# A change to a kernel

A Trainium2 kernel in raw Bass. Each change is traced through the code before it is run; then its result is given, and at the end why.

## The inputs

From the reference program:

~~~python
kernel_name = 'mk_adaln_d1_jaxref_r4_9b2dc8'
~~~

The reference program's inputs, by name, type and shape:

~~~text
L0_attn_x: float32 [4, 512, 512]
L0_attn_ln1_g: float32 [512]
L0_attn_ln1_b: float32 [512]
L0_attn_ln2_g: float32 [512]
L0_attn_ln2_b: float32 [512]
L0_attn_tm_decay: float32 [512]
L0_attn_tm_first: float32 [512]
L0_attn_tm_mk: float32 [1, 1, 512]
L0_attn_tm_mv: float32 [1, 1, 512]
L0_attn_tm_mr: float32 [1, 1, 512]
L0_attn_Wk: float32 [512, 512]
L0_attn_Wv: float32 [512, 512]
L0_attn_Wr: float32 [512, 512]
L0_attn_Wo: float32 [512, 512]
L0_attn_cm_mk: float32 [1, 1, 512]
L0_attn_cm_mr: float32 [1, 1, 512]
L0_attn_Wkey: float32 [2048, 512]
L0_attn_Wval: float32 [512, 2048]
L0_attn_Wcr: float32 [512, 512]
L0_ffn_Wsh_up: float32 [2, 512, 256]
L0_ffn_Wsh_down: float32 [2, 256, 512]
L0_ffn_Wrt_up: float32 [16, 512, 256]
L0_ffn_Wrt_down: float32 [16, 256, 512]
L0_ffn_W_router: float32 [512, 16]
L0_c: float32 [4, 512]
L0_wmod: float32 [512, 3072]
~~~

## The kernel

This version passes the check below. Parts that the changes do not touch are left out, as marked.

~~~python
from contextlib import ExitStack
import concourse.bass as bass
from concourse import mybir
F32 = mybir.dt.float32
F32R = mybir.dt.float32r
BF16 = mybir.dt.bfloat16
I32 = mybir.dt.int32
ALU = mybir.AluOpType
ACT = mybir.ActivationFunctionType
AX = mybir.AxisListType
P = 128
H = 512
KT = H // P
NB = 4
T = 512
TT = T // P
NT = NB * TT
F = 4 * H
MF = F // P
EPS = 1e-5
UNIT = KT * H
HALF = UNIT // 2
NE = 16
NS = NB * T * 2 // P + NE
FULL = NB * T * 2 // P
NSX = NS + 4
RING = 7
BASE = 2
PRE = RING - BASE
AHEAD = 2
NH5 = 6
NG = 5
NSILU = 4
UNIT_SLOT = [0, 1, 2, 3, 7, 4, 5, 6]
# ... lines 35 to 37 left out
    def __init__(self, sem, step=1):
        self.sem, self.step, self.n = sem, step, 0
    def up(self, ins):
        self.n += 1
        ins.then_inc(self.sem, self.step)
        return self.n
def adaln_block(nc, x_d, c_d, wmod_d, vecs_d, wtm_d, wcm_d, wrt_d, wex_d, out_d):
    top = ExitStack()
    with top:
        def sem(name):
            return top.enter_context(nc.semaphore(name))
        def sbuf(stack, name, shape, dt=F32):
            return stack.enter_context(nc.sbuf_tensor(name, shape, dt))
        def psum(stack, name, shape, dt=F32):
            return stack.enter_context(nc.psum_tensor(name, shape, dt))
        mod_s = nc.dram_tensor("mod_s", (6, NB, H), F32).ap()
        h0_s = nc.dram_tensor("h0_s", (NT, P, H), F32).ap()
        x2_s = nc.dram_tensor("x2_s", (NT, P, H), F32).ap()
        x4_s = nc.dram_tensor("x4_s", (NT, P, H), F32).ap()
        h5_s = nc.dram_tensor("h5_s", (NT, P, H), F32).ap()
        h5T_s = nc.dram_tensor("h5T_s", (NB, P, KT, T), F32).ap()
        base_s = nc.dram_tensor("base_s", (NT, P, H), F32).ap()
        xs_s = nc.dram_tensor("xs_s", (NSX * P, H), F32).ap()
        ys_s = nc.dram_tensor("ys_s", (NSX * P, H), F32).ap()
        sr_s = nc.dram_tensor("sr_s", (NT, P, H), F32).ap()
        xk2_s = nc.dram_tensor("xk2_s", (NB, KT, P, T), F32).ap()
# ... lines 64 to 149 left out
        h5l = sbuf(ph3, "h5l", [P, NH5, H])
        lg = sbuf(ph3, "lg", [P, NT, NE])
        pr = sbuf(ph3, "pr", [P, NT, NE])
        oh = sbuf(ph3, "oh", [P, 2, NT, NE])
        tmp = sbuf(ph3, "tmp", [P, NT, NE])
# ... lines 155 to 246 left out
        s_basest = [sem("s_basest0"), sem("s_basest1")]
        s_sub = sem("s_sub")
        s_exp = sem("s_exp")
        s_cho = sem("s_cho")
        s_pf = sem("s_pf")
# ... lines 252 to 315 left out
        block = top.enter_context(nc.Block())
        def mm3(pe, out, lhs, rhs, first, last):
            pe.matmul(out, lhs[0], rhs[0], start=first, stop=False)
            pe.matmul(out, lhs[0], rhs[1], start=False, stop=False)
            return pe.matmul(out, lhs[1], rhs[0], start=False, stop=last)
        w_of = {"K": wkv_w[:, 0], "V": wkv_w[:, 1], "R": wro_w[:, 0], "O": wro_w[:, 1], "S": wro_w[:, 2]}
        w_load_order = ["K", "V", "R", "O", "S"]
# ... lines 323 to 331 left out
        def xk_stored(n):
            return 16 * sum(1 for i in range(n) if i % 2 == (n - 1) % 2 and raw_order[i // KT][0] == "X")
        def cm_half(n):
            n -= 10
            return wcm_d[n // 2, :, (n % 2) * HALF:(n % 2 + 1) * HALF]
        def ex_half(n):
            n -= 26
            return wex_d[n // 2, :, (n % 2) * HALF:(n % 2 + 1) * HALF]
        def h5l_uses(i):
            return len(range(i, NT, NH5))
        def ring_slot(e):
            return (BASE + e) % RING
        def ex_free():
            last = (NB - 1) * MF
            return [(s_kk, last + 4), (s_kv, last + 4), (s_kk, last + 8), (s_kv, last + 8),
                    (s_kv, last + 12), (s_kk, last + 16), (s_kv, last + 16)]
        def cm_unit(u):
            return cm_w[:, UNIT_SLOT[u]]
        def cm_free():
            return [mm_count("K", NB - 1, 3), mm_count("V", NB - 1, 3), mm_count("R", NB - 1, 3),
                    mm_count("O", NB - 1, 3), mm_count("O", NB - 1, 3)] + 3 * [mm_count("S", NB - 1, 3)]
        def raw_count(s, b, k):
            return raw_order.index((s, b)) * KT + k + 1
        def split_count(s, b, k):
            return split_order.index((s, b)) * KT + k + 1
        def hn_count(kind, b, j):
            return turns.index((kind, b)) * TT + j + 1
        def hT_count(kind, b):
            return (turns.index((kind, b)) + 1) * TT
        def stage_index(s, b):
            return order1.index((s, b))
        def mm_count(s, b, j):
            return order1.index((s, b)) * 4 + j + 1
        def mix_slot(s, b):
            return split_order.index((s, b)) % 2
        def bank_free(eng, s, b, j):
            i = stage_index(s, b)
            if i == 0:
                return
            s0, b0 = order1[i - 1]
            eng.wait_ge(used_by[s0], b0 * 4 + j + 1)
        @block.sync
        def _(sp):
# ... lines 375 to 380 left out
            def load_x(b, tiles=range(TT)):
                for j in tiles:
                    t = b * TT + j
                    if b:
                        sp.wait_ge(s_h0st[j], 16 * b)
                        sp.wait_ge(s_hn, hn_count(1, b - 1, j))
                    sp.dma_start(xb[:, j], x_d[t]).then_inc(s_x[j], 16)
            def load_bc(b):
                if b == 0:
                    sp.wait_ge(s_modst, 32)
                else:
                    sp.wait_ge(s_h0, TT * b)
                sp.dma_start(ca_bc[:, :], mod_s[1, b:b + 1, :].partition_broadcast(P)).then_inc(s_bc, 16)
                sp.dma_start(sa_bc[:, :], mod_s[0, b:b + 1, :].partition_broadcast(P)).then_inc(s_bc, 16)
            def load_half(n, src):
                if n >= 2:
                    sp.wait_ge(s_whi, n - 1)
                    sp.wait_ge(s_wlo, n - 1)
                sp.dma_start(stage[:, n % 2], src).then_inc(s_stage[n % 2], 16)
# ... lines 400 to 409 left out
            def load_tm(n):
                load_half(n, wtm_d[n // 2, :, (n % 2) * HALF:(n % 2 + 1) * HALF])
            load_tm(0)
            load_tm(1)
# ... lines 414 to 421 left out
            def store_h0(b, tiles=range(TT)):
                for j in tiles:
                    t = b * TT + j
                    sp.wait_ge(s_h0, t + 1)
                    sp.dma_start(h0_s[t], xb[:, j]).then_inc(s_h0st[j], 16)
# ... lines 427 to 433 left out
            def store_x2(b, tiles):
                for j in tiles:
                    t = b * TT + j
                    sp.wait_ge(s_x2, t + 1)
                    sp.dma_start(x2_s[t], x2b[:, j]).then_inc(s_x2st[j], 16)
            def store_xk(b):
                for k in range(KT):
                    n = b * KT + k
                    sp.wait_ge(s_raw, raw_count("X", b, k))
                    sp.dma_start(xk2_s[b, k], raw[:, (raw_count("X", b, k) - 1) % 2]).then_inc(
                        s_xkst[(raw_count("X", b, k) - 1) % 2], 16)
            def load_xk(b, tiles=range(KT)):
                for k in tiles:
                    n = b * KT + k
                    if n >= 2:
                        sp.wait_ge(s_xklo, n - 1)
                    sp.dma_start(xkr[:, n % 2], xk2_s[b, k]).then_inc(s_xkr[n % 2], 16)
            def store_sr(b, tiles=range(TT)):
                for j in tiles:
                    t = b * TT + j
                    sp.wait_ge(s_sr, t + 1)
                    sp.dma_start(sr_s[t], srb[:, t % 2]).then_inc(s_srst[t % 2], 16)
# ... lines 456 to 464 left out
            for b in range(NB):
# ... lines 466 to 482 left out
                if b == NB - 1:
                    load_half(10, cm_half(10))
                    load_half(11, cm_half(11))
                store_x2(b, [0])
                load_h0(b, [2])
                store_x2(b, [1])
                load_h0(b, [3])
                store_x2(b, [2, 3])
            load_half(12, cm_half(12))
            load_half(13, cm_half(13))
            for n in range(2):
                sp.wait_ge(s_xkst[n], xk_stored((len(raw_order) - 1) * KT - 1 + n))
# ... lines 495 to 498 left out
            store_sr(NB - 1, [0, 1])
            load_half(14, cm_half(14))
            load_half(15, cm_half(15))
            store_sr(NB - 1, [2, 3])
            for n in range(16, 26):
                load_half(n, cm_half(n))
            for j in range(TT):
                sp.wait_ge(s_x2st[j], 16 * NB)
# ... lines 507 to 512 left out
            def load_bc2(b):
                if b:
                    sp.wait_ge(s_h5, TT * b)
                for i, m in enumerate((2, 4, 3)):
                    sp.dma_start(bc2[:, i], mod_s[m, b:b + 1, :].partition_broadcast(P)).then_inc(s_bc2, 16)
# ... lines 518 to 531 left out
            def store_tile(t):
                sp.wait_ge(s_x4, t + 1)
                sp.dma_start(x4_s[t], x4b[:, t % TT]).then_inc(s_x4st[t % 2], 16)
                load_tile(t + 2)
                sp.wait_ge(s_h5, t + 1)
                sp.dma_start(h5_s[t], h5b[:, t % 2]).then_inc(s_h5st[t % 2], 16)
            def store_h5T(t):
                sp.wait_ge(s_h5T, t + 1)
                j = t % TT
                sp.dma_start(h5T_s[t // TT, :, :, j * P:(j + 1) * P], h5T[:, t % 2]).then_inc(s_h5Tst[t % 2], 16)
            def load_h5r(n):
                b, k = divmod(n, KT)
                if n == 0:
                    sp.wait_ge(s_xklo, NB * KT)
                if k == 0:
                    for i in range(2):
                        sp.wait_ge(s_h5Tst[i], 32 * (b + 1))
                if n >= 2:
                    sp.wait_ge(s_htlo, n - 1)
                sp.dma_start(h5r[:, n % 2], h5T_s[b, :, k, :]).then_inc(s_h5r[n % 2], 16)
            load_bc2(0)
            load_sr(0)
            load_tile(0)
            load_tile(1)
            for b in range(NB):
                if b == NB - 1:
                    for n in range(26, 36):
                        if n == 34:
                            load_h5r(0)
                            load_h5r(1)
                        load_half(n, ex_half(n))
                    load_h5r(2)
                    load_h5r(3)
                if b + 1 < NB:
                    load_xk(b + 1)
                clear_slots(b)
                if b == NB - 1:
                    load_h5r(KT)
                for j in range(TT):
                    t = b * TT + j
                    store_tile(t)
                    if b == NB - 1:
                        for n in {0: (5,), 1: (6, 7)}.get(j, ()):
                            load_h5r(n)
                    if t >= 1:
                        store_h5T(t - 1)
                if b + 1 < NB:
                    load_bc2(b + 1)
                    load_sr(b + 1)
            for i in range(2):
                sp.wait_ge(s_x4st[i], 16 * NT // 2)
            sp.wait_ge(s_h5, NT)
            def load_gb(b):
                if b:
                    sp.wait_ge(s_gsh, b * TT)
                sp.dma_start(gb_bc[:, :], mod_s[5, b:b + 1, :].partition_broadcast(P)).then_inc(s_gb, 16)
            def load_x4(t):
                if t >= 2:
                    sp.wait_ge(s_base, t - 1)
                sp.dma_start(x4l[:, t % 2], x4_s[t]).then_inc(s_x4l[t % 2], 16)
            def store_base(t):
                sp.wait_ge(s_base, t + 1)
                sp.dma_start(base_s[t], yb[:, t % 2]).then_inc(s_basest[t % 2], 16)
            def load_h5l(t):
                if t >= NH5:
                    sp.wait_ge(s_scat[t % NH5], 32 * (t // NH5))
                sp.dma_start(h5l[:, t % NH5], h5_s[t]).then_inc(s_h5l[t % NH5], 16)
            load_gb(0)
            load_x4(0)
            load_x4(1)
            store_h5T(NT - 1)
            for i in range(2):
                sp.wait_ge(s_h5st[i], 16 * NT // 2)
            for n in (36, 37):
                load_half(n, ex_half(n))
            for t in range(4):
                load_h5l(t)
            for t in range(NT):
                store_base(t)
                if t + 2 < NT:
                    load_x4(t + 2)
                if t % TT == TT - 2 and t + 2 < NT:
                    load_gb(t // TT + 1)
                for n in {2: (4, 5), 6: (6, 7), 7: (8, 9), 8: (10, 11), 9: (12, 13), 10: (14, 15)}.get(t, ()):
                    load_h5l(n)
                for n in {0: (8, 9), 1: (10, 11), 4: (12,), 5: (13,), 6: (14,), 7: (15,)}.get(t, ()):
                    load_h5r(n)
                if t in (1, 2):
                    load_half(37 + t, ex_half(37 + t))
            for i in range(NH5):
                sp.wait_ge(s_scat[i], 32 * h5l_uses(i))
            sp.wait_ge(s_dn, NT)
            sp.wait_ge(s_zero, 16 * (2 * NSX - FULL))
            def rows(a, q):
                return a.rearrange("(s p) h -> s p h", p=P)[bass.ds(q, 1)].rearrange("s p h -> (s p) h")
            def load_xs(q, par, wait=None):
                if wait is not None:
                    sp.wait_ge(s_tx, wait)
                sp.dma_start(xsb[:, par], rows(xs_s, q)).then_inc(s_xs[par], 16)
            def store_y(q, par, count):
                sp.wait_ge(s_y4, count)
                sp.dma_start(rows(ys_s, q), ysb[:, par]).then_inc(s_yst[par], 16)
            load_xs(0, 0)
            load_xs(1, 1)
            load_xs(2, 0, 1)
            load_xs(3, 1, 2)
            pairs = sp.value_load(tend[0:1, NE:NE + 1], min_val=NE // 2, max_val=NS // 2)
            with sp.Fori(0, pairs) as i:
                load_xs(i * 2 + 4, 0, i * 2 + 3)
                store_y(i * 2, 0, i * 2 + 1 + AHEAD)
                load_xs(i * 2 + 5, 1, i * 2 + 4)
                store_y(i * 2 + 1, 1, i * 2 + 2 + AHEAD)
            store_y(pairs * 2, 0, pairs * 2 + 1 + AHEAD)
            sp.wait_ge(s_yst[0], pairs * 16 + 32)
            sp.sem_inc(s_end, 1)
            sp.wait_ge(s_yst[1], pairs * 16 + 16)
            sp.sem_inc(s_end, 1)
            for t in range(NT):
                sp.wait_ge(s_o4, t + 1)
                sp.dma_start(out_d[t], g1b[:, t % NG]).then_inc(s_out[t % NG], 16)
            for i in range(NG):
                sp.wait_ge(s_out[i], 16 * (NB + len(range(i, NT, NG))))
        @block.tensor
        def _(pe):
            def modulation(i):
                pe.wait_ge(s_wmod[i], 16)
                for k in range(KT):
                    mm = pe.matmul(mm_ps[i % 4][0:NB, :], cT[:, k, :], wmod[:, i, k, :],
                                   start=k == 0, stop=k == KT - 1)
                mm.then_inc(s_modps, 1)
            def turn(kind, b, tiles=range(TT)):
                for j in tiles:
                    n = hn_count(kind, b, j)
                    pe.wait_ge(s_hn, n)
                    if n > 2:
                        pe.wait_ge(s_hT, n - 2)
                    for k in range(KT):
                        mm = pe.transpose(tp_ps[(n - 1) % 2][:, k, :], hn[:, (n - 1) % 2, k * P:(k + 1) * P],
                                          ident[:, :])
                    mm.then_inc(s_tp, 1)
            def channels_out(s, b, tiles=range(KT)):
                m_ = mix[:, mix_slot(s, b)]
                if b == 0:
                    n = 2 * (w_load_order.index(s) + 1)
                    pe.wait_ge(s_whi, n)
                    pe.wait_ge(s_wlo, n)
                for m in tiles:
                    bank_free(pe, s, b, m)
                    for k in range(KT):
                        if m == 0:
                            pe.wait_ge(s_mhi, split_count(s, b, k))
                            pe.wait_ge(s_mlo, split_count(s, b, k))
                        w = [w_of[s][:, i, k, m * P:(m + 1) * P] for i in range(2)]
                        mm = mm3(pe, mm_ps[m][:, :], w, [m_[:, i, k, :] for i in range(2)],
                                 k == 0, k == KT - 1)
                    mm.then_inc(s_mm, 1)
            def tokens_out(s, b, tiles=range(TT)):
                if b == 0:
                    n = 2 * (w_load_order.index(s) + 1)
# ... lines 691 to 784 left out
            def turn5(t):
                pe.wait_ge(s_h5, t + 1)
                if t:
                    pe.wait_ge(s_h5T, t)
                for k in range(KT):
                    mm = pe.transpose(t5_ps[:, k, :], h5b[:, t % 2, k * P:(k + 1) * P], ident[:, :])
                mm.then_inc(s_t5, 1)
            def router(t):
                pe.wait_ge(s_h5T, t + 1)
                for k in range(KT):
                    mm = pe.matmul(rt_ps[:, t, :], h5T[:, t % 2, k, :], wrt[:, k, :], start=k == 0, stop=k == KT - 1)
                mm.then_inc(s_rt, 1)
            for g in range(NB * MF + 2):
                b, m = divmod(g, MF)
                if m == 0 and b:
                    value(g - 2)
                if g < NB * MF:
                    key(g)
                if g >= 2 and m:
                    value(g - 2)
                if b and 4 <= m < 4 + TT:
                    turn5((b - 1) * TT + m - 4)
                if b and 5 <= m < 5 + TT:
                    router((b - 1) * TT + m - 5)
            def shared_up(b, tiles=range(KT)):
                for m in tiles:
                    n = b * KT + m
                    if n >= 2:
                        pe.wait_ge(s_midlo, n - 1)
                    else:
                        pe.wait_ge(s_silo, NB * MF)
                    if n == 0:
                        pe.wait_ge(s_whi, 28)
                        pe.wait_ge(s_wlo, 28)
                    for k in range(KT):
                        if m == 0:
                            pe.wait_ge(s_hthi, b * KT + k + 1)
                            pe.wait_ge(s_htlo, b * KT + k + 1)
                        w = [ex_w[:, 0, i, k * H + m * P:k * H + (m + 1) * P] for i in range(2)]
                        mm = mm3(pe, up_ps[n % 2][:, :], w, [ht[:, i, k, :] for i in range(2)], k == 0, k == KT - 1)
                    mm.then_inc(s_up, 1)
            def shared_down(b, tiles=range(TT)):
                if b == 0 and 0 in tiles:
                    pe.wait_ge(s_whi, 30)
                    pe.wait_ge(s_wlo, 30)
                for j in tiles:
                    t = b * TT + j
                    if t >= 3:
                        pe.wait_ge(s_gsh, t - 2)
                    else:
                        pe.wait_ge(s_kvr, NT)
                    for k in range(KT):
                        if j == 0:
                            pe.wait_ge(s_midhi, b * KT + k + 1)
                            pe.wait_ge(s_midlo, b * KT + k + 1)
                        a = [mid[:, b % 2, i, k, j * P:(j + 1) * P] for i in range(2)]
                        w = [ex_w[:, 1, i, k * H:(k + 1) * H] for i in range(2)]
                        mm = mm3(pe, dn_ps[t % 3][:, :], a, w, k == 0, k == KT - 1)
                    mm.then_inc(s_dn, 1)
            def prefix_sums():
                pe.wait_ge(s_cho, 1)
                pe.wait_ge(s_con, 12)
                c = chosen[:, :, :].rearrange("p t e -> p (t e)")
                pe.matmul(pf_ps[:, 0].rearrange("p t e -> p (t e)"), upper[:, :], c, start=True, stop=True)
                pe.matmul(pf_ps[:, 1].rearrange("p t e -> p (t e)"), onesb[:, :].to_broadcast([P, P]), c, start=True, stop=True)\
                    .then_inc(s_pf, 1)
            last = NT - TT
            shared_up(0)
            turn5(last)
            shared_down(0, [0])
            turn5(last + 1)
            router(last)
            shared_down(0, [1])
            turn5(last + 2)
            router(last + 1)
            shared_down(0, [2])
            shared_up(1, [0])
            turn5(last + 3)
            router(last + 2)
            shared_up(1, [1])
            shared_up(1, [2, 3])
            router(last + 3)
            shared_down(0, [3])
            shared_down(1, [0, 1, 2])
            prefix_sums()
            shared_down(1, [3])
            shared_up(2)
            shared_down(2)
            shared_up(3)
            shared_down(3)
            pe.wait_ge(s_pos, 2)
            pe.wait_ge(s_gsh, NT)
            def turn_x(q, par, xs_count, free_count):
                pe.wait_ge(s_xs[par], xs_count)
                if free_count is not None:
                    pe.wait_ge(s_txhi, free_count)
                    pe.wait_ge(s_txlo, free_count)
                for k in range(KT):
                    mm = pe.transpose(xs_ps[par][:, k, :], xsb[:, par, k * P:(k + 1) * P], ident[:, :])
                mm.then_inc(s_tx, 1)
            def expert_of(q):
                both = pe.value_load(tab[0:1, 0, bass.ds(q, 1)], min_val=0, max_val=8 * NE - 1)
                return both, nc.s_assert_within(
                    both & 7, 0, RING - 1, skip_runtime_bounds_check_because="the low bits are (.. mod RING)")
            def up(word, r, par, count, free_count):
                pe.wait_ge(s_exr, word + 1)
                pe.wait_ge(s_txhi, count)
                pe.wait_ge(s_txlo, count)
                if free_count is not None:
                    pe.wait_ge(s_g4, free_count)
                for k in range(KT):
                    a = [xsT[:, par, i, k, :] for i in range(2)]
                    w = [ex_w[:, bass.ds(r, 1), i, k * (H // 2):(k + 1) * (H // 2)].rearrange("p a c -> p (a c)")
                         for i in range(2)]
                    mm = mm3(pe, up4_ps[par][:, 0:H // 2], a, w, k == 0, k == KT - 1)
                mm.then_inc(s_u4, 1)
            def turn_m(q, par, count, free_count):
                pe.wait_ge(s_g4, count)
                if free_count is not None:
                    pe.wait_ge(s_tmhi, free_count)
                    pe.wait_ge(s_tmlo, free_count)
                for k in range(2):
                    mm = pe.transpose(tm_ps[:, k, :], mb[:, par, k * P:(k + 1) * P], ident[:, :])
                mm.then_inc(s_tm, 1)
            def down(r, par, count, free_count):
                pe.wait_ge(s_tmhi, count)
                pe.wait_ge(s_tmlo, count)
                pe.wait_ge(s_y4, free_count)
                for k in range(2):
                    a = [mbT[:, par, i, k, :] for i in range(2)]
                    w = [ex_w[:, bass.ds(r, 1), i, HALF + k * H:HALF + (k + 1) * H].rearrange("p a c -> p (a c)")
                         for i in range(2)]
                    mm = mm3(pe, dn4_ps[par][:, :], a, w, k == 0, k == 1)
                mm.then_inc(s_d4, 1)
            turn_x(0, 0, 16, None)
            first = expert_of(0)
            up(*first, 0, 1, None)
            turn_x(1, 1, 16, None)
            turn_m(0, 0, 1, None)
            pairs = pe.value_load(tend[0:1, NE:NE + 1], min_val=NE // 2, max_val=NS // 2)
            with pe.Fori(0, pairs) as i:
                e1, r1 = expert_of(i * 2 + 1)
                up(e1, r1, 1, i * 2 + 2, i * 2 + 1)
                turn_x(i * 2 + 2, 0, i * 16 + 32, i * 2 + 1)
                _, r0 = expert_of(i * 2)
                down(r0, 0, i * 2 + 1, i * 2 + 1)
                turn_m(i * 2 + 1, 1, i * 2 + 2, i * 2 + 1)
                e2, r2 = expert_of(i * 2 + 2)
                up(e2, r2, 0, i * 2 + 3, i * 2 + 2)
                turn_x(i * 2 + 3, 1, i * 16 + 32, i * 2 + 2)
                down(r1, 1, i * 2 + 2, i * 2 + 2)
                turn_m(i * 2 + 2, 0, i * 2 + 3, i * 2 + 2)
            _, r = expert_of(pairs * 2)
            down(r, 0, pairs * 2 + 1, pairs * 2 + 1)
        @block.vector
        def _(dve):
            own = Count(s_dve)
            def done(ins):
                dve.wait_ge(s_dve, own.up(ins))
# ... lines 944 to 954 left out
            def first_norm_a(b, j):
                t = b * TT + j
                dve.wait_ge(s_x[j], 16 * (b + 1))
                variance(xb[:, j], st1, mv1, t, 1, s_st1)
# ... lines 959 to 965 left out
            def first_norm_c(b, j):
                t = b * TT + j
                dve.wait_ge(s_h0, t + 1)
                variance(xb[:, j], st2, mv2, t, 1, s_st2)
# ... lines 970 to 986 left out
            def differences(kind, b):
                dve.wait_ge(s_hT, hT_count(kind, b))
                for k in range(KT):
                    ins = dve.tensor_tensor(dT[:, k, :], hT[:, k, 1:T + 1], hT[:, k, 0:T], ALU.subtract)
                    ins.then_inc(s_dT, 1)
                dve.wait_ge(s_dT, turns.index((kind, b)) * KT + KT)
# ... lines 993 to 1006 left out
            def k_out(b, tiles):
                for m in tiles:
                    dve.wait_ge(s_kw, b * KT + m + 1)
                    dve.scalar_tensor_tensor(out=eT[:, m, :], in0=eT[:, m, :], scalar=PP0, in1=eT[:, m, :],
                                             op0=ALU.max, op1=ALU.subtract).then_inc(s_ke, 1)
            def v_out(b, tiles):
                for m in tiles:
                    dve.wait_ge(s_e2, b * KT + m + 1)
                    dve.wait_ge(s_mm, mm_count("V", b, m))
                    dve.tensor_tensor(eT[:, m, :], mm_ps[m][:, :], eT[:, m, :], ALU.mult).then_inc(s_vm, 1)
            def r_out(b, tiles):
                for m in tiles:
                    dve.wait_ge(s_sig, b * KT + m + 1)
                    dve.wait_ge(s_va, b * KT + m + 1)
                    dve.tensor_tensor(eT[:, m, :], eT[:, m, :], sig[:, m % 2], ALU.mult).then_inc(s_rw, 1)
# ... lines 1022 to 1119 left out
            def silu_lo(g):
                dve.wait_ge(s_sihi, g + 1)
                dve.tensor_tensor(silu[:, g % NSILU, 1, :], kk_ps[g % 2][:, :], silu[:, g % NSILU, 0, :].bitcast(F32),
                                  ALU.subtract).then_inc(s_silo, 1)
            def post_a(t):
                dve.wait_ge(s_kv, (t // TT + 1) * MF)
                dve.wait_ge(s_lds[t % TT], 16 * (t // TT + 1))
                if t >= TT:
                    dve.wait_ge(s_gx3, t - TT + 1)
                dve.tensor_tensor(x4b[:, t % TT], kv_ps[t % TT][:, :], x4b[:, t % TT], ALU.mult).then_inc(s_kvr, 1)
            def post_b(t):
                dve.wait_ge(s_x3, t + 1)
                dve.wait_ge(s_bc2, 48 * (t // TT + 1))
                dve.tensor_tensor(x4b[:, t % TT], x4b[:, t % TT], bc2[:, 0], ALU.mult).then_inc(s_gx3, 1)
# ... lines 1134 to 1148 left out
            def xk_lo(b, tiles):
                for k in tiles:
                    n = b * KT + k
                    dve.wait_ge(s_xkhi, n + 1)
                    dve.tensor_tensor(xk[:, 1, k, :], xkr[:, n % 2], xk[:, 0, k, :].bitcast(F32), ALU.subtract)\
                        .then_inc(s_xklo, 1)
# ... lines 1155 to 1170 left out
            def weight_lo(n):
                w = ex_w[:, (n - 26) // 2, :, (n % 2) * HALF:(n % 2 + 1) * HALF]
                dve.wait_ge(s_whi, n + 1)
                dve.tensor_tensor(w[:, 1], stage[:, n % 2], w[:, 0].bitcast(F32), ALU.subtract).then_inc(s_wlo, 1)
            def ht_lo(b, tiles):
                for k in tiles:
                    n = b * KT + k
                    dve.wait_ge(s_hthi, n + 1)
                    dve.tensor_tensor(ht[:, 1, k, :], h5r[:, n % 2], ht[:, 0, k, :].bitcast(F32), ALU.subtract)\
                        .then_inc(s_htlo, 1)
            def mid_lo(n):
                b, m = divmod(n, KT)
                dve.wait_ge(s_midhi, n + 1)
                dve.tensor_tensor(mid[:, b % 2, 1, m, :], up_ps[n % 2][:, :], mid[:, b % 2, 0, m, :].bitcast(F32),
                                  ALU.subtract).then_inc(s_midlo, 1)
            def gb_shared(t):
                dve.wait_ge(s_dn, t + 1)
                dve.wait_ge(s_gb, 16 * (t // TT + 1))
                if t >= 2:
                    dve.wait_ge(s_basest[t % 2], 16 * (t // 2))
                dve.tensor_tensor(yb[:, t % 2], dn_ps[t % 3][:, :], gb_bc[:, :], ALU.mult).then_inc(s_gsh, 1)
                dve.wait_ge(s_gsh, t + 1)
                dve.wait_ge(s_x4l[t % 2], 16 * (t // 2 + 1))
                dve.tensor_tensor(yb[:, t % 2], yb[:, t % 2], x4l[:, t % 2], ALU.add).then_inc(s_base, 1)
            def per_token(v):
                return v.rearrange("p (t a) -> p t a", a=1).to_broadcast([P, NT, NE])
            def per_expert(v):
                return v.rearrange("p (a e) -> p a e", a=1).to_broadcast([P, NT, NE])
            def choose(c):
                g = gates[:, c, :]
                done(dve.tensor_reduce(g, pr[:, :, :], AX.X, ALU.max))
                done(dve.tensor_tensor(tmp[:, :, :], pr[:, :, :], per_token(g), ALU.is_equal))
                done(dve.tensor_tensor(tmp[:, :, :], tmp[:, :, :], per_expert(rev[:, :]), ALU.mult))
                done(dve.tensor_reduce(red[:, :], tmp[:, :, :], AX.X, ALU.max))
                done(dve.tensor_tensor(oh[:, c], per_expert(rev[:, :]), per_token(red[:, :]), ALU.is_equal))
            def route_a():
                dve.wait_ge(s_con, 12)
                dve.wait_ge(s_rt, NT)
                for i in range(2):
                    dve.wait_ge(s_h5Tst[i], 16 * NT // 2)
                done(dve.tensor_copy(lg[:, :, :], rt_ps[:, :, :]))
                done(dve.tensor_reduce(red[:, :], lg[:, :, :], AX.X, ALU.max))
                dve.tensor_tensor(lg[:, :, :], lg[:, :, :], per_token(red[:, :]), ALU.subtract).then_inc(s_sub, 1)
            def route_b():
                dve.wait_ge(s_exp, 1)
                done(dve.tensor_reduce(red[:, :], pr[:, :, :], AX.X, ALU.add))
                done(dve.reciprocal(red2[:, :], red[:, :]))
                done(dve.tensor_tensor(pr[:, :, :], pr[:, :, :], per_token(red2[:, :]), ALU.mult))
            def route_c():
                done(dve.scalar_tensor_tensor(out=pr[:, :, :], in0=oh[:, 0], scalar=-2.0, in1=pr[:, :, :],
                                              op0=ALU.mult, op1=ALU.add))
                choose(1)
                dve.tensor_tensor(chosen[:, :, :], oh[:, 0], oh[:, 1], ALU.add).then_inc(s_cho, 1)
            def place_a():
                dve.wait_ge(s_pf, 1)
                done(dve.memset(off[:, 0, :], 0.0))
                for t in range(NT):
                    done(dve.tensor_tensor(off[:, t + 1, :], off[:, t, :], pf_ps[:, 1, t, :], ALU.add))
            def place_b():
                count = off[:, NT, :]
                done(dve.tensor_tensor(tmp[:, 0:NE, :], count.rearrange("p (e a) -> p e a", a=1)
                                       .to_broadcast([P, NE, NE]),
                                       thr[:, :].rearrange("p (a k) -> p a k", a=1).to_broadcast([P, NE, NE]),
                                       ALU.is_gt))
                done(dve.tensor_reduce(ntile[:, :], tmp[:, 0:NE, :], AX.X, ALU.add))
                done(dve.tensor_tensor_scan(tends[:, :], ones16[:, :].to_broadcast([P, NE]), ntile[:, :], 0.0, ALU.mult, ALU.add))
                done(dve.tensor_tensor(ntile[:, :], tends[:, :], ntile[:, :], ALU.subtract))
                done(dve.tensor_scalar(ntile[:, :], ntile[:, :], float(P), None, ALU.mult))
                done(dve.tensor_tensor(off[:, 0:NT, :], off[:, 0:NT, :], per_expert(ntile[:, :]), ALU.add))
                done(dve.tensor_tensor(off[:, 0:NT, :], off[:, 0:NT, :], pf_ps[:, 0], ALU.add))
            def place_c():
                for c in range(2):
                    done(dve.tensor_tensor(tmp[:, :, :], off[:, 0:NT, :], oh[:, c], ALU.mult))
                    done(dve.tensor_reduce(red[:, :], tmp[:, :, :], AX.X, ALU.add))
                    ins = dve.tensor_copy(pos[:, c, :], red[:, :])
                    if c == 0:
                        done(ins)
                    else:
                        ins.then_inc(s_pos, 1)
            def place_d():
                done(dve.tensor_tensor(cmp[:, :, :],
                                       tends[0:1, :].rearrange("p (a e) -> p a e", a=1).to_broadcast([1, NSX, NE]),
                                       sidx[:, :].rearrange("p (s a) -> p s a", a=1).to_broadcast([1, NSX, NE]),
                                       ALU.is_le))
                done(dve.tensor_reduce(tabf[:, 0], cmp[:, :, :], AX.X, ALU.add))
                done(dve.tensor_scalar(tabf[:, 0], tabf[:, 0], float(NE - 1), None, ALU.min))
                done(dve.tensor_scalar(tabf[:, 1], tabf[:, 0], float(BASE), None, ALU.add))
                for r in range(RING, NE - 1 + BASE + 1, RING):
                    done(dve.tensor_scalar(tabf[:, 2], tabf[:, 0], float(r - BASE), float(-RING), ALU.is_ge, ALU.mult))
                    done(dve.tensor_tensor(tabf[:, 1], tabf[:, 1], tabf[:, 2], ALU.add))
                done(dve.scalar_tensor_tensor(out=tabf[:, 1], in0=tabf[:, 0], scalar=8.0, in1=tabf[:, 1],
                                              op0=ALU.mult, op1=ALU.add))
                done(dve.tensor_copy(tab[:, 0], tabf[:, 1]))
                done(dve.tensor_copy(tend[:, 0:NE], tends[0:1, :]))
                done(dve.tensor_reduce(tabf[:, 3, 0:1], thr2(), AX.X, ALU.add))
                dve.tensor_copy(tend[:, NE:NE + 1], tabf[:, 3, 0:1]).then_inc(s_pos, 1)
            def thr2():
                done(dve.tensor_scalar(tabf[:, 2, :], sidx[:, :], 2.0, 1.0, ALU.mult, ALU.add))
                done(dve.tensor_scalar(tabf[:, 2, :], tabf[:, 2, :], tends[0:1, NE - 1:NE], None, ALU.is_lt))
                return tabf[:, 2, :]
            for j in range(TT):
                post_a(NT - TT + j)
            t = NT - TT
            post_b(t)
            mid_lo(0)
            post_b(t + 1)
            mid_lo(1)
            post_c(t)
            post_d(t)
            for i in (2, 3):
                mid_lo(i)
                post_b(t + i)
                post_c(t + i - 1)
                post_d(t + i - 1)
            post_c(t + 3)
            post_d(t + 3)
            gb_shared(0)
            dve.wait_ge(s_wlo, 34)
            weight_lo(34)
            weight_lo(35)
            gb_shared(1)
            for m in range(KT):
                mid_lo(KT + m)
            route_a()
            route_b()
            choose(0)
            gb_shared(2)
            weight_lo(36)
            ht_lo(2, [0, 1])
            gb_shared(3)
            route_c()
            weight_lo(37)
            gb_shared(4)
            ht_lo(2, [2, 3])
            place_a()
            gb_shared(5)
            place_b()
            gb_shared(6)
            place_c()
            mid_lo(8)
            gb_shared(7)
            mid_lo(9)
            weight_lo(38)
            weight_lo(39)
            place_d()
            mid_lo(10)
            mid_lo(11)
            gb_shared(8)
            ht_lo(3, [0, 1])
            gb_shared(9)
            ht_lo(3, [2, 3])
            mid_lo(12)
            gb_shared(10)
            mid_lo(13)
            gb_shared(11)
            mid_lo(14)
            mid_lo(15)
            for t in range(3 * TT, NT):
                gb_shared(t)
            def turned_lo(par, count):
                dve.wait_ge(s_txhi, count)
                dve.tensor_tensor(xsT[:, par, 1], xs_ps[par][:, :, :], xsT[:, par, 0].bitcast(F32), ALU.subtract)\
                    .then_inc(s_txlo, 1)
            def turned_mid_lo(par, count):
                dve.wait_ge(s_tmhi, count)
                dve.tensor_tensor(mbT[:, par, 1], tm_ps[:, 0:2, :], mbT[:, par, 0].bitcast(F32), ALU.subtract)\
                    .then_inc(s_tmlo, 1)
            def y_out(par, count, stored):
                dve.wait_ge(s_d4, count)
                if stored is not None:
                    dve.wait_ge(s_yst[par], stored)
                dve.tensor_copy(ysb[:, par], dn4_ps[par][:, :]).then_inc(s_y4, 1)
            dve.sem_inc(s_y4, AHEAD)
            dve.sem_inc(s_yst[1], 16)
            dve.sem_inc(s_yst[0], 16)
            turned_lo(0, 1)
            turned_lo(1, 2)
            turned_mid_lo(0, 1)
            pairs = dve.value_load(tend[0:1, NE:NE + 1], min_val=NE // 2, max_val=NS // 2)
            with dve.Fori(0, pairs) as i:
                turned_lo(0, i * 2 + 3)
                y_out(0, i * 2 + 1, i * 16 + 16)
                turned_mid_lo(1, i * 2 + 2)
                turned_lo(1, i * 2 + 4)
                y_out(1, i * 2 + 2, i * 16 + 16)
                turned_mid_lo(0, i * 2 + 3)
            y_out(0, pairs * 2 + 1, pairs * 16 + 16)
            for t in range(NT):
                b = t // TT
                dve.wait_ge(s_o1, t + 1)
                done(dve.scalar_tensor_tensor(out=g1b[:, t % NG], in0=g2b[:, t % NG], scalar=gates[:, 1, t:t + 1],
                                              in1=g1b[:, t % NG], op0=ALU.mult, op1=ALU.add))
                dve.wait_ge(s_bsl, 16 * (NT + NB))
                done(dve.tensor_tensor(g1b[:, t % NG], g1b[:, t % NG], gb2[:, b], ALU.mult))
                dve.wait_ge(s_bsl, 16 * (NT + NB))
                dve.tensor_tensor(g1b[:, t % NG], g1b[:, t % NG], bsb[:, t], ALU.add).then_inc(s_o4, 1)
        @block.scalar
        def _(act):
            act.wait_ge(s_small, 48)
            act.activation(sgc[:, :, :], cT[:, :, :], ACT.Sigmoid).then_inc(s_csil, 1)
            def weight_hi(n):
                act.wait_ge(s_stage[n % 2], 16 * (n // 2 + 1))
                if n < 10:
                    w = w_of[w_load_order[n // 2]]
                elif n >= 26:
                    u = (n - 26) // 2
                    w = ex_w[:, u].rearrange("p i (k c) -> p i k c", c=H)
                    act.wait_ge(*ex_free()[u])
                else:
                    w = cm_unit((n - 10) // 2)
                    act.wait_ge(s_mm, cm_free()[(n - 10) // 2])
                k0 = (n % 2) * KT // 2
                act.activation(w[:, 0, k0:k0 + KT // 2, :], stage[:, n % 2].rearrange("p (k c) -> p k c", c=H),
                               ACT.Copy).then_inc(s_whi, 1)
            def to_hT(kind, b, tiles=range(TT)):
                g, o = (V_G1, V_B1) if kind == 1 else (V_G2, V_B2)
                i = turns.index((kind, b))
                if i:
                    k0, b0 = turns[i - 1]
                    last = ("R", b0) if k0 == 1 else ("X", b0)
                    act.wait_ge(s_raw, raw_count(*last, KT - 1))
                for j in tiles:
                    n = hn_count(kind, b, j)
# ... lines 1394 to 1413 left out
            def exps(b, tiles):
                for m in tiles:
                    n = b * KT + m
                    act.wait_ge(s_ke, n + 1)
                    if n >= 2:
                        act.wait_ge(s_va, n - 1)
                    act.activation(rec[:, m % 2], eT[:, m, :], ACT.Exp).then_inc(s_rec, 1)
                    act.wait_ge(s_rec, n + 1)
                    act.activation(eT[:, m, :], eT[:, m, :], ACT.Exp, scale=-1.0).then_inc(s_e2, 1)
            def sigmoids(b, tiles):
                for m in tiles:
# ... lines 1425 to 1505 left out
                        act.wait_ge(s_kk, b * MF)
                    act.activation(xk[:, 0, k, :], xkr[:, n % 2], ACT.Copy).then_inc(s_xkhi, 1)
            def silu_hi(g):
                act.wait_ge(s_kk, g + 1)
                act.activation(kk_ps[g % 2][:, :], kk_ps[g % 2][:, :], ACT.Silu).then_inc(s_silu, 1)
                act.wait_ge(s_silu, g + 1)
                if g >= NSILU:
                    act.wait_ge(s_kv, g - NSILU + 1)
                act.activation(silu[:, g % NSILU, 0, :], kk_ps[g % 2][:, :], ACT.Copy).then_inc(s_sihi, 1)
            def to_h5T(t):
                act.wait_ge(s_t5, t + 1)
                if t >= 2:
                    act.wait_ge(s_h5Tst[t % 2], 16 * (t // 2))
                    act.wait_ge(s_rt, t - 1)
                act.activation(h5T[:, t % 2], t5_ps[:, :, :], ACT.Copy).then_inc(s_h5T, 1)
            def ht_hi(b, tiles=range(KT)):
                for k in tiles:
                    n = b * KT + k
                    act.wait_ge(s_h5r[n % 2], 16 * (n // 2 + 1))
                    if n == 0:
                        act.wait_ge(s_kk, (NB - 1) * MF + 12)
                    if b:
                        act.wait_ge(s_up, b * KT)
                    act.activation(ht[:, 0, k, :], h5r[:, n % 2], ACT.Copy).then_inc(s_hthi, 1)
            act.wait_ge(s_raw, raw_count("X", NB - 1, KT - 1))
            xk_hi(0, [0, 1])
            sr_out(NB - 1, [0, 1])
            xk_hi(0, [2, 3])
            sr_out(NB - 1, [2, 3])
            weight_hi(14)
            weight_hi(15)
            for g in range(NB * MF):
                b, m = divmod(g, MF)
                if m == MF - 1 and b + 1 < NB:
                    xk_hi(b + 1, [0, 1])
                silu_hi(g)
                if g < 5:
                    weight_hi(16 + 2 * g)
                    weight_hi(17 + 2 * g)
                if b and 4 <= m < 4 + TT:
                    to_h5T((b - 1) * TT + m - 4)
                if m == MF - 1 and b + 1 < NB:
                    xk_hi(b + 1, [2, 3])
                if b == NB - 1 and m >= 6 and m % 2 == 0 and m < 14:
                    weight_hi(20 + m)
                    weight_hi(21 + m)
                if b == NB - 1 and m >= 12:
                    ht_hi(0, [m - 12])
            def gelu(b, tiles=range(KT)):
                for m in tiles:
                    n = b * KT + m
                    act.wait_ge(s_up, n + 1)
                    act.activation(up_ps[n % 2][:, :], up_ps[n % 2][:, :], ACT.Gelu).then_inc(s_gelu, 1)
                    act.wait_ge(s_gelu, n + 1)
                    if b == 0 and m == 0:
                        act.wait_ge(s_kv, NB * MF)
                    if b >= 2:
                        act.wait_ge(s_dn, (b - 1) * TT)
                    act.activation(mid[:, b % 2, 0, m, :], up_ps[n % 2][:, :], ACT.Copy).then_inc(s_midhi, 1)
            gelu(0)
            to_h5T(NT - 4)
            ht_hi(1, [0, 1])
            to_h5T(NT - 3)
            ht_hi(1, [2, 3])
            to_h5T(NT - 2)
            weight_hi(34)
            weight_hi(35)
            gelu(1, [0])
            to_h5T(NT - 1)
            gelu(1, [1])
            gelu(1, [2, 3])
            weight_hi(36)
            act.wait_ge(s_sub, 1)
            act.activation(pr[:, :, :], lg[:, :, :], ACT.Exp).then_inc(s_exp, 1)
            weight_hi(37)
            ht_hi(2)
            weight_hi(38)
            gelu(2, [0])
            weight_hi(39)
            gelu(2, [1, 2, 3])
            ht_hi(3)
            gelu(3)
            def turned_hi(par, count):
                act.wait_ge(s_tx, count)
                act.activation(xsT[:, par, 0], xs_ps[par][:, :, :], ACT.Copy).then_inc(s_txhi, 1)
            def gelu4(par, count):
                act.wait_ge(s_u4, count)
                act.activation(mb[:, par], up4_ps[par][:, 0:H // 2], ACT.Gelu).then_inc(s_g4, 1)
            def turned_mid_hi(par, count):
                act.wait_ge(s_tm, count)
                act.activation(mbT[:, par, 0], tm_ps[:, 0:2, :], ACT.Copy).then_inc(s_tmhi, 1)
            turned_hi(0, 1)
            gelu4(0, 1)
            turned_hi(1, 2)
            turned_mid_hi(0, 1)
            pairs = act.value_load(tend[0:1, NE:NE + 1], min_val=NE // 2, max_val=NS // 2)
            with act.Fori(0, pairs) as i:
                gelu4(1, i * 2 + 2)
                turned_hi(0, i * 2 + 3)
                turned_mid_hi(1, i * 2 + 2)
                gelu4(0, i * 2 + 3)
                turned_hi(1, i * 2 + 4)
                turned_mid_hi(0, i * 2 + 3)
            for t in range(NT):
                act.wait_ge(s_scat[t % NG], 32 * (h5l_uses(t % NG) + t // NG + 1))
                act.activation(g1b[:, t % NG], g1b[:, t % NG], ACT.Copy, scale=gates[:, 0, t:t + 1]).then_inc(s_o1, 1)
        @block.gpsimd
        def _(pool):
            pool.memset(ident[:, :], 0.0).then_inc(s_id, 1)
            pool.wait_ge(s_id, 1)
            pool.affine_select(out=ident[:, :], in_=ident[:, :], compare_op=ALU.not_equal, fill=1.0, base=0,
                               pattern=[[-1, P]], channel_multiplier=1).then_inc(s_const, 1)
            pool.memset(zero[:, :], 0.0).then_inc(s_con, 1)
            pool.memset(onesb[:, :], 1.0).then_inc(s_con, 1)
            pool.memset(upper[:, :], 1.0).then_inc(s_con, 1)
            pool.memset(ones16[:, :], 1.0).then_inc(s_con, 1)
            pool.iota(iot[:, 0:NE], [[128, NE]], base=0, channel_multiplier=0).then_inc(s_con, 1)
            pool.wait_ge(s_con, 5)
            pool.tensor_copy(thr[:, :], iot[:, 0:NE]).then_inc(s_con, 1)
            pool.affine_select(out=upper[:, :], in_=upper[:, :], compare_op=ALU.is_gt, fill=0.0, base=0,
                               pattern=[[1, P]], channel_multiplier=-1).then_inc(s_con, 1)
            pool.wait_ge(s_con, 7)
            pool.memset(thr[:, 0:1], -1.0).then_inc(s_con, 1)
            pool.iota(iot[:, 0:NE], [[-1, NE]], base=NE, channel_multiplier=0).then_inc(s_con, 1)
            pool.wait_ge(s_con, 9)
            pool.tensor_copy(rev[:, :], iot[:, 0:NE]).then_inc(s_con, 1)
            pool.wait_ge(s_con, 10)
            pool.iota(iot[:, :], [[1, NSX]], base=0, channel_multiplier=0).then_inc(s_con, 1)
            pool.wait_ge(s_con, 11)
            pool.tensor_copy(sidx[:, :], iot[0:1, :]).then_inc(s_con, 1)
            pool.memset(neghalf[:, :], -0.5).then_inc(s_id, 1)
            pool.wait_ge(s_id, 2)
            def weight_lo(n):
                if n < 10:
                    w = w_of[w_load_order[n // 2]]
                elif n < 26:
                    w = cm_unit((n - 10) // 2)
                else:
                    w = ex_w[:, (n - 26) // 2].rearrange("p i (k c) -> p i k c", c=H)
                k0 = (n % 2) * KT // 2
                pool.wait_ge(s_whi, n + 1)
                pool.tensor_tensor(w[:, 1, k0:k0 + KT // 2, :], stage[:, n % 2].rearrange("p (k c) -> p k c", c=H),
                                   w[:, 0, k0:k0 + KT // 2, :].bitcast(F32), ALU.subtract).then_inc(s_wlo, 1)
            def rsqrt(rs, mv, b, j, s_in, s_out):
                pool.wait_ge(s_in, b * TT + j + 1)
                pool.tensor_tensor(rs[:, j:j + 1], mv[:, j, 1:2], neghalf[:, :], ALU.pow).then_inc(s_out, 1)
            def h0_out(b, j):
                pool.wait_ge(s_hca, b * TT + j + 1)
                pool.tensor_tensor(xb[:, j], xb[:, j], sa_bc[:, :], ALU.add).then_inc(s_h0, 1)
# ... lines 1655 to 1661 left out
            def wkv(b, tiles):
                for m in tiles:
                    pool.wait_ge(s_vm, b * KT + m + 1)
                    pool.tensor_tensor(eT[:, m, :], eT[:, m, :], rec[:, m % 2], ALU.mult).then_inc(s_va, 1)
            def rw_lo(b, m):
                pool.wait_ge(s_rwhi, b * KT + m + 1)
                pool.tensor_tensor(rw[:, 1, m, :], eT[:, m, :], rw[:, 0, m, :].bitcast(F32), ALU.subtract)\
                    .then_inc(s_rwlo, 1)
            def mixed_lo(s, b, tiles=range(KT)):
                i = split_order.index((s, b))
                for k in tiles:
                    pool.wait_ge(s_mhi, split_count(s, b, k))
                    pool.tensor_tensor(mix[:, i % 2, 1, k, :], raw[:, (raw_count(s, b, k) - 1) % 2],
                                       mix[:, i % 2, 0, k, :].bitcast(F32), ALU.subtract).then_inc(s_mlo, 1)
# ... lines 1676 to 1729 left out
            def first_xk_lo():
                for k in range(KT):
                    pool.wait_ge(s_xkhi, k + 1)
                    pool.tensor_tensor(xk[:, 1, k, :], xkr[:, k % 2], xk[:, 0, k, :].bitcast(F32), ALU.subtract)\
                        .then_inc(s_xklo, 1)
            def post(t):
                pool.wait_ge(s_kvr, t + 1)
                pool.wait_ge(s_ld[t % 2], 32 * (t // 2 + 1))
                pool.tensor_tensor(x4b[:, t % TT], x4b[:, t % TT], ld[:, t % 2, 0], ALU.add).then_inc(s_x3, 1)
                pool.wait_ge(s_gx3, t + 1)
                pool.tensor_tensor(x4b[:, t % TT], x4b[:, t % TT], ld[:, t % 2, 1], ALU.add).then_inc(s_x4, 1)
# ... lines 1741 to 1748 left out
            def posts(b):
                for i in range(TT + 1):
                    if i < TT:
                        post(b * TT + i)
                    if i:
                        post_norm(b * TT + i - 1)
# ... lines 1755 to 1763 left out
            def ht_lo(b):
                for k in range(KT):
                    n = b * KT + k
                    pool.wait_ge(s_hthi, n + 1)
                    pool.tensor_tensor(ht[:, 1, k, :], h5r[:, n % 2], ht[:, 0, k, :].bitcast(F32), ALU.subtract)\
                        .then_inc(s_htlo, 1)
            def scatter(t):
                pool.wait_ge(s_h5l[t % NH5], 16 * (t // NH5 + 1))
                for c in range(2):
                    pool.indirect_dma_start(xs_s, bass.IndirectOffsetOnAxis(ap=pos[:, c, t:t + 1], axis=0),
                                            h5l[:, t % NH5], None).then_inc(s_scat[t % NH5], 16)
# ... lines 1775 to 1777 left out
            def expert_load(n):
                if n >= 2:
                    pool.wait_ge(s_exd, 2 * (n - 1))
                e = PRE + n // 2
                pool.dma_start(stage[:, n % 2], wex_d[2 + e, :, (n % 2) * HALF:(n % 2 + 1) * HALF])\
                    .then_inc(s_exs[n % 2], 16)
# ... lines 1784 to 1831 left out
def kernel(**inputs):
# ... lines 1833 to 1836 left out
    def tiled(w):
        k, n = w.shape
        return np.ascontiguousarray(w.reshape(k // 128, 128, n).transpose(1, 0, 2).reshape(128, -1))
# ... lines 1840 to 1857 left out
    for name, a in ins.items():
        a = np.ascontiguousarray(a)
        arrays[f"in_{name}"] = a
        args.append(nc.dram_tensor(f"in_{name}", a.shape, mb.dt.from_np(a.dtype), kind="ExternalInput").ap())
    out = nc.dram_tensor("out_0", (16, 128, 512), mb.dt.float32, kind="ExternalOutput").ap()
# ... lines 1863 to 1866 left out
~~~

## The check

Each version is built for the chip and then run in the instruction-level simulator with its race detector on. The run must end, and the outputs must be finite and agree with the reference within bounds. A version can fail by a data race, a semaphore race, a deadlock, NaN or inf, wrong values, a read of memory that it has not written, or a refusal by the build. The simulator fills memory that was never written with NaN and refuses most reads of bytes that still belong to an earlier tile. The race detector takes semaphore waits and drains, with what follows from them, as order. Queue order serves between TensorE's matmuls and transposes, except in the row-tile case below; on another engine it does not order a compute instruction's write after an earlier compute instruction's read, whatever the distance. It also counts as data races, when nothing orders them, two engines on one PSUM bank and 32-partition quadrant, reads included; two matmuls from different row tiles of one tiling mode into one bank and quadrant; and two Pool instructions in which different Q7 cores both read or both write the same 16 partitions, the cores being counted from each operand's start partition. A wait on an engine's compute instruction covers its earlier compute instructions. Most reads of SBUF or PSUM bytes last written under another tensor's name are refused, padding included.

## Change 1, to the kernel above

~~~diff
--- before.py
+++ after.py
@@ -862,12 +862,12 @@
             turn5(last + 3)
             router(last + 2)
             shared_up(1, [1])
+            router(last + 3)
             shared_up(1, [2, 3])
-            router(last + 3)
             shared_down(0, [3])
-            shared_down(1, [0, 1, 2])
+            shared_down(1, [0, 1])
             prefix_sums()
-            shared_down(1, [3])
+            shared_down(1, [2, 3])
             shared_up(2)
             shared_down(2)
             shared_up(3)
@@ -1289,24 +1289,26 @@
             weight_lo(34)
             weight_lo(35)
             gb_shared(1)
-            for m in range(KT):
-                mid_lo(KT + m)
+            mid_lo(4)
+            mid_lo(5)
             route_a()
+            mid_lo(6)
             route_b()
             choose(0)
+            mid_lo(7)
+            route_c()
             gb_shared(2)
+            gb_shared(3)
+            place_a()
+            place_b()
+            gb_shared(4)
             weight_lo(36)
+            place_c()
             ht_lo(2, [0, 1])
-            gb_shared(3)
-            route_c()
             weight_lo(37)
-            gb_shared(4)
             ht_lo(2, [2, 3])
-            place_a()
             gb_shared(5)
-            place_b()
             gb_shared(6)
-            place_c()
             mid_lo(8)
             gb_shared(7)
             mid_lo(9)
@@ -1573,10 +1575,10 @@
             gelu(1, [0])
             to_h5T(NT - 1)
             gelu(1, [1])
+            act.wait_ge(s_sub, 1)
+            act.activation(pr[:, :, :], lg[:, :, :], ACT.Exp).then_inc(s_exp, 1)
             gelu(1, [2, 3])
             weight_hi(36)
-            act.wait_ge(s_sub, 1)
-            act.activation(pr[:, :, :], lg[:, :, :], ACT.Exp).then_inc(s_exp, 1)
             weight_hi(37)
             ht_hi(2)
             weight_hi(38)
~~~

### Trace

1. Hunks in diff order.
 - PE: `router(last + 3)` moves ahead of `shared_up(1, [2, 3])` (rt_ps, s_rt). `prefix_sums()` moves from after token tile 6 to after tile 5 (pf_ps, s_pf, dn_ps).
 - DVE: mid_lo(6) and mid_lo(7) are spread around route_a, route_b and choose(0). route_c, place_a and place_b move up. gb_shared(2), (3) and (4) now stand before weight_lo(36), place_c and `ht_lo(2, [0, 1])` (s_gsh, s_base, s_wlo, s_htlo, yb, stage, h5r).
 - ACT: the Exp into pr moves ahead of `gelu(1, [2, 3])` (s_sub, s_exp).

2. Does the earlier router(15) block? It waits `s_h5T` >= 16, from to_h5T(15), which ACT runs after gelu(1,[0]). That gelu needs s_up 5, so PE shared_up(1,[0]), which is earlier in PE order. turn5(15) is also earlier. s_rt reaches 16 with no dependence on up(1,[2,3]).

3. Does the earlier Exp block ACT? It waits s_sub 1 from route_a. DVE reaches route_a after mid_lo(5), which needs s_midhi 6; that comes from gelu(1,[1]), just ahead of the Exp. route_a also needs both h5Tst counts at 128. The last is store_h5T(15) on SP, placed after load_x4(1) and before load_half(36), so it needs nothing later. Then mid_lo(6) needs midhi 7, gelu(1,[2]) and PE up n=6, which waits midlo >= 5 from mid_lo(4). Exp precedes that gelu and needs only s_sub. No cycle.

4. PE against DVE around prefix_sums. shared_down(1,[0]) (t=4) needs gsh >= 2 and midlo >= 8: mid_lo(7) is before route_c. t=5 needs gsh >= 3, from gb_shared(2), which needs dn >= 3, from down(0,[2]). prefix_sums needs s_cho, from route_c, before gb_shared(2). gb_shared(3) needs dn >= 4, from down(0,[3]), which needs gsh >= 1. place_a then gets s_pf. This ring is open: DVE passes place_a if gb_shared(3) passes.

5. Does gb_shared(3) pass its SP waits? `dve.wait_ge(s_basest[t % 2], 16 * (t // 2))` gives s_basest[1] >= 16, from store_base(1). s_x4l[1] >= 32 comes from load_x4(3). Both stand at the head of SP's t=1 trip. At t=0 SP does store_base(0), load_x4(2), load_h5r(8) and (9), which need s_htlo >= 7 and 8. Those are counts of batch 1, hthi for which ACT gives in ht_hi(1); Pool's calls of ht_lo are in omitted lines. The printed DVE calls begin at batch 2.

6. Can gb_shared(4) pass? It needs s_basest[0] >= 32, so two stores on parity 0: store_base(0) and store_base(2). It also needs s_x4l[0] >= 48, so load_x4(4). Both are in SP's t=2 trip. What stands between SP's t=1 head and t=2?
 - `1: (10, 11)` runs load_h5r(10): `sp.wait_ge(s_htlo, n - 1)`, s_htlo >= 9.
 - load_h5r(11): s_htlo >= 10.
 - `load_half(37 + t, ...)` at t=1 is load_half(38): s_whi >= 37 and s_wlo >= 37.

7. Who supplies them? Count 9 of s_htlo is the first tile of `ht_lo(2, [0, 1])` on DVE. It now stands after gb_shared(4) and place_c. Count 37 of s_wlo is weight_lo(36): DVE waits s_wlo 34, then adds 35 and 36 with weight_lo(34) and (35), and 37 with weight_lo(36). That too now follows gb_shared(4). So DVE in gb_shared(4) waits for store_base(2); SP, in order, waits at load_h5r(10) for DVE's ht_lo(2). Could Pool give the ninth htlo? The omitted Pool calls could matter there, but the printed DVE calls do batches 2 and 3, eight of sixteen tiles. The s_wlo ring closes independently with printed counts: Pool's 34, then DVE's.

8. Comparison with the old order: gb_shared(2), weight_lo(36), ht_lo(2,[0,1]), gb_shared(3). Old s_wlo 37 and s_htlo 10 came before gb_shared(4), so SP reached t=2. The hunk inverted exactly that pair.

9. Remaining places. place_b reading pf_ps and off still follows s_pf. place_c's later move only delays s_pos, needed by the scatters. choose uses tmp and red on DVE with `done` waits. PSUM bank placement is in omitted lines, so no claim on it.

10. Weighing: the ring of steps 6 and 7 holds on every schedule, since each side is a single in-order queue. No race or value fault is established ahead of it. Forecast: instructions stop with DVE in gb_shared(4) and SP at load_h5r(10).

Verdict before the run: it deadlocks (chance of passing: 3 in 100).

### Result

The version deadlocked.

~~~text
DeadlockException: Deadlock detected!
simulate(): machine quiescent with 29 timeline(s) still parked — deadlock:
  core 0 I-4632: parked on SemWait { wait: SyncWait { sync_type: semaphore, id: 175, ant_name: Some("s_gsh"), wait_mode: sem_ge_imm, wait_value: Some(5), wait_reg: None }, receive_overhead_ns: 29 }
  core 0 I-6963: parked on SemWait { wait: SyncWait { sync_type: semaphore, id: 177, ant_name: Some("s_gb"), wait_mode: sem_ge_imm, wait_value: Some(32), wait_reg: None }, receive_overhead_ns: 11 }
  core 0 I-768: parked on SemWait { wait: SyncWait { sync_type: semaphore, id: 169, ant_name: Some("s_htlo"), wait_mode: sem_ge_imm, wait_value: Some(9), wait_reg: None }, receive_overhead_ns: 0 }
  core 0 I-8471: parked on SemWait { wait: SyncWait { sync_type: semaphore, id: 166, ant_name: Some("s_h5r0"), wait_mode: sem_ge_imm, wait_value: Some(96), wait_reg: None }, receive_overhead_ns: 4 }
  core 0 I-9208: parked on SemWait { wait: SyncWait { sync_type: se
~~~

## Trying a fix

Steps 6 and 7 found this ring. In the message, `s_htlo` 9 is SP's `load_h5r(10)`. `s_gb` 32 is `gb_shared(4)`, whose `load_gb(1)` also stands in SP's t=2 trip. `s_gsh` 5 is PE's token tile 7 waiting on that call. The message is cut after `s_h5r0` 96.

~~~diff
--- before.py
+++ after.py
@@ -1302,8 +1302,8 @@
             place_a()
             place_b()
-            gb_shared(4)
             weight_lo(36)
             place_c()
             ht_lo(2, [0, 1])
+            gb_shared(4)
             weight_lo(37)
             ht_lo(2, [2, 3])
~~~

With `weight_lo(36)` and both tiles of `ht_lo(2, [0, 1])` first, `s_wlo` reaches 37 and `s_htlo` 10, so SP reaches `load_gb(1)`. `ht_hi(2)` gets its first tiles from `load_h5r(8)` and `load_h5r(9)`, already issued. For `gb_shared(5)`, SP needs `s_wlo` 38, which `weight_lo(37)` gives before it. The remaining risk is a race on a PSUM bank or a left-out Pool wait that the deadlock hid; it weighs little. Chance of passing: 86 in 100.

The patched version passed the check.

The run confirms that the patched order ends without deadlock, race or wrong values; it was not run on a chip, and no variant tested each moved line alone. The patch cures the ring. It gives up the change's early place for `gb_shared(4)`, which now also follows `place_c()`. By the code the ring does not ask for that: `gb_shared(4)` could stand before `place_c()`, if `ht_lo(2, [0, 1])` came first.

## Why change 1 failed

The deciding rule comes from the code: each engine's program meets its waits in order, so when each of two programs is parked at a wait whose supplier stands behind the other's wait, neither wait ever ends. Before the change, `weight_lo(36)` and `ht_lo(2, [0, 1])` preceded even `gb_shared(3)`. A chip would hang too; the Trainium skill, under debugging hangs, lists unsatisfiable semaphore waits as a cause.

The trace in hindsight. The forecast was right. Steps 6 and 7 decided it, with the SP–DVE ring.

Step 7 is false in "DVE in gb_shared(4) waits for store_base(2)": the earlier wait for `s_gb` parks it. Step 6 omits that wait; its s_basest[0] >= 32 and s_x4l[0] >= 48 recount correctly and lie in the same t = 2 trip.

Step 9 is false in "place_c's later move": the change takes it from after `gb_shared(6)` to before `gb_shared(5)`, so earlier.

Step 7's doubt whether omitted Pool calls give the ninth `s_htlo` is settled by I-768, parked on it. Step 5 left open who supplies batch 1; SP reaching `load_h5r(10)` shows that those counts came. The pass of the patched version shows that the patched order holds no second fault that the check finds.

To carry over. When work is reordered on one engine, take each moved wait, find the place in the other engine's program that supplies it (here a trip of SP's loop), and check that no wait before that place needs an increment now placed behind the moved wait.
